# A change to a kernel

A Trainium2 kernel in Tile for eight cores. Each change is traced through the code before it is run; then its result is given, and at the end why.

## The inputs

From the reference program:

~~~python
kernel_name = 'mk_macaron_d1_jaxref_r8_beb9ea'
_drawn_inputs = setup_float32
def setup_float32(seed: int=0):
    np.random.seed(seed)
    _w = jnp.asarray
    def _L0_attn_setup():
        import jax, jax.numpy as jnp
        import numpy as np
        D_MODEL = 128
        N_HEAD = 16
        HEAD_DIM = D_MODEL // N_HEAD
        EPS = 1e-06
        B, T = (4, 128)
        def _eml(x, agg, eps=EPS):
            return jnp.log(jnp.abs(x) + eps) - jnp.log(agg + eps)
        def _split_heads(t):
            b, s, _ = t.shape
            return t.reshape(b, s, N_HEAD, HEAD_DIM).transpose(0, 2, 1, 3)
        key = jax.random.key(0)
        k0, k1, k2, k3 = jax.random.split(key, 4)
        x = jax.random.normal(k0, (B, T, D_MODEL), dtype=jnp.float32)
        bound = 0.1 / np.sqrt(D_MODEL)
        w_qkv = jax.random.uniform(k1, (3 * D_MODEL, D_MODEL), jnp.float32, -bound, bound)
        w_ky = jax.random.uniform(k2, (D_MODEL, D_MODEL), jnp.float32, -bound, bound)
        w_proj = jax.random.uniform(k3, (D_MODEL, D_MODEL), jnp.float32, -bound, bound)
        return {'x': x, 'w_qkv': w_qkv, 'w_ky': w_ky, 'w_proj': w_proj}
    _L0_attn_in = _L0_attn_setup()
    def _L0_ffn_setup():
        import jax, jax.numpy as jnp
        import numpy as np
        S, N, D, F, E = (256, 8, 128, 512, 8)
        STD = 0.02
        key = jax.random.key(0)
        ks = jax.random.split(key, 5)
        x = jax.random.normal(ks[0], (S, N, D), dtype=jnp.float32)
        Wg = jax.random.normal(ks[1], (E, D), dtype=jnp.float32) * STD
        W1 = jax.random.normal(ks[2], (E, F, D), dtype=jnp.float32) * STD
        b1 = jnp.zeros((E, F), dtype=jnp.float32)
        W2 = jax.random.normal(ks[3], (E, D, F), dtype=jnp.float32) * STD
        b2 = jnp.zeros((E, D), dtype=jnp.float32)
        return {'x': x, 'Wg': Wg, 'W1': W1, 'b1': b1, 'W2': W2, 'b2': b2}
    _L0_ffn_in = _L0_ffn_setup()
    _d = {'L0_attn_x': _L0_attn_in['x'], 'L0_attn_w_qkv': _L0_attn_in['w_qkv'], 'L0_attn_w_ky': _L0_attn_in['w_ky'], 'L0_attn_w_proj': _L0_attn_in['w_proj'], 'L0_ffn_Wg': _L0_ffn_in['Wg'], 'L0_ffn_W1': _L0_ffn_in['W1'], 'L0_ffn_b1': _L0_ffn_in['b1'], 'L0_ffn_W2': _L0_ffn_in['W2'], 'L0_ffn_b2': _L0_ffn_in['b2']}
    _x0 = _d['L0_attn_x']
    _d['L0_attn_x'] = jax.random.normal(jax.random.fold_in(jax.random.key(0), 1), (4, 512, 128), dtype=_x0.dtype)
    del _x0
    return _d
def setup_float32(seed=0):
    import zlib
    import numpy as np
    out = dict(_drawn_inputs(seed))
    spreads = {'L0_ffn_b1': (0.0, 0.8), 'L0_ffn_b2': (0.0, 0.457)}
    factors = {'L0_attn_w_qkv': 8.0,
     'L0_attn_w_ky': 8.0,
     'L0_attn_w_proj': 8.0,
     'L0_ffn_Wg': 2.965,
     'L0_ffn_W1': 5.925,
     'L0_ffn_W2': 5.367}
    for name, (base, spread) in spreads.items():
        noise = np.random.default_rng([zlib.crc32(name.encode()), seed]).standard_normal(out[name].shape)
        drawn = base * np.exp(spread * noise) if base else spread * noise
        out[name] = jnp.asarray(drawn.astype(out[name].dtype))
    for name, factor in factors.items():
        out[name] = (out[name] * factor).astype(out[name].dtype)
    return out
def setup_inputs():
    return {k: jnp.asarray(v).astype(jnp.bfloat16) for k, v in setup_float32(0).items()}
~~~

## The kernel

This version passes the check below. Parts that the changes do not touch are left out, as marked.

~~~python
import math
from concourse import mybir, bass
from concourse.libnrt import get_dma_mask_from_physical, logical_to_physical_core_id, PhysicalAddress
AF = mybir.ActivationFunctionType
ALU = mybir.AluOpType
AX = mybir.AxisListType
PSUM = bass.MemoryType.PSUM
BF = mybir.dt.bfloat16
F16 = mybir.dt.float16
F32 = mybir.dt.float32
I32 = mybir.dt.int32
U32 = mybir.dt.uint32
ET = mybir.EngineType
EPS = 1e-6
CM = 96
C1, C2 = 64, 80
def input_shard_spec():
    return {
        "L0_attn_x": (("core_a", "core_b"), "hbm", None),
        "L0_attn_w_ky": ("hbm", None),
# ... lines 21 to 26 left out
def peer(arm, r):
    ph = phys(arm, r)
    pa = PhysicalAddress.from_phys(ph)
    return dict(pid=pa.pnc, routing_id=arm.pa.rid, dma_engine_mask=get_dma_mask_from_physical(arm.pa.phys, ph))
# ... lines 31 to 40 left out
ABS.110 LN.102 PV.100 ABS.111 LN.110 PV.102 NA LN.111 PV.110 PV.111 NB
# ... lines 42 to 45 left out
def kernel(tc, ins, outs):
    nc = tc.nc
    with tc.sbuf_pool(name="cst", bufs=1) as cst, tc.sbuf_pool(name="wk", bufs=2) as wk, \
# ... lines 49 to 51 left out
        body(tc, nc, ins, outs, cst, wk, eb, gbp, pp, pp1)
def body(tc, nc, ins, outs, cst, wk, eb, gbp, pp, pp1):
    x = ins["L0_attn_x"]
    out = outs[0]
    ve, ac, te, gp = nc.vector, nc.scalar, nc.tensor, nc.gpsimd
    def big():
        return pp.tile([128, 2, 512], F32, name="big")
    def bank(n):
        return pp1.tile([128, 512], F32, name=n)
    W1 = cst.tile([128, 8, 512], BF, name="W1")
    W2 = cst.tile([128, 8, 512], BF, name="W2")
    xall = cst.tile([128, 2, 256], BF, name="xall")
    oall = cst.tile([128, 2, 2, 64], BF, name="oall")
    every = cst.tile([128, 8, 256], BF, name="every")
    w1n = cst.tile([128, 4, 128], BF, name="w1n")
    nc.sync.dma_start(out=w1n[:], in_=ins["L0_ffn_W1"][0].rearrange("(f c) d -> f c d", c=4))
    xb = cst.tile([128, 2, 128], BF, name="xb")
    nc.scalar.dma_start(out=xb[:], in_=x[0].rearrange("(p t) d -> p t d", t=2))
    ac.preload_act_table_set("natural_log_exp_and_others")
    wgn = cst.tile([8, 128], BF, name="wgn")
    nc.sync.dma_start(out=wgn[:], in_=ins["L0_ffn_Wg"][:, :])
    w2n = cst.tile([128, 512], BF, name="w2n")
    nc.sync.dma_start(out=w2n[:], in_=ins["L0_ffn_W2"][0])
    b1z = cst.tile([128, 512], BF, name="b1z")
    ysb = cst.tile([128, 8, 128], BF, name="ysb")
    b2z = cst.tile([8, 128], BF, name="b2z")
    wpn = cst.tile([128, 128], BF, name="wpn")
    wqn = cst.tile([64, 4, 128], BF, name="wqn")
    dif = cst.tile([128, 128], F32, name="dif")
    gp.iota(dif[:], pattern=[[1, 128]], base=0, channel_multiplier=-1, allow_small_or_imprecise_dtypes=True)
    ones = cst.tile([128, 256], BF, name="ones")
    ve.memset(ones[:], 1.0)
    ident = cst.tile([128, 128], BF, name="ident")
    ve.tensor_scalar(out=ident[:], in0=dif[:], scalar1=0.0, scalar2=None, op0=ALU.is_equal)
    with tc.collective(replica_groups=[list(range(8))],
                       shared_outs=[W1[:], W2[:], xall[:], oall[:], every[:]], sems=5) as cc:
        body2(tc, nc, ins, out, cst, wk, eb, gbp, pp, pp1, cc, locals())
def body2(tc, nc, ins, out, cst, wk, eb, gbp, pp, pp1, cc, L):
    W1, W2, xall, oall, every = (L[k] for k in ("W1", "W2", "xall", "oall", "every"))
    w1n, xb, wgn, w2n, b1z, b2z, ysb, wpn, wqn, dif, ones, ident = (L[k] for k in (
        "w1n", "xb", "wgn", "w2n", "b1z", "b2z", "ysb", "wpn", "wqn", "dif", "ones", "ident"))
    ve, ac, te, gp = nc.vector, nc.scalar, nc.tensor, nc.gpsimd
    def big():
        return pp.tile([128, 2, 512], F32, name="big")
    def bank(n):
        return pp1.tile([128, 512], F32, name=n)
    ve.memset(b1z[:], 0.0)
    for i in range(2):
        nc.sync.dma_start(out=b1z[32 * i:32 * i + 8, :], in_=ins["L0_ffn_b1"][:, :])
    indf = cst.tile([128, 8], F32, name="indf")
    for i in range(4):
        gp.iota(indf[32 * i:32 * i + 32], pattern=[[1, 8]], base=0, channel_multiplier=-1, allow_small_or_imprecise_dtypes=True)
    iota8 = cst.tile([128, 8], F32, name="iota8")
    gp.iota(iota8[:], pattern=[[1, 8]], base=0, channel_multiplier=0, allow_small_or_imprecise_dtypes=True)
# ... lines 106 to 116 stand in the diff
    ve.tensor_scalar(out=identf[:], in0=dif[:], scalar1=0.0, scalar2=None, op0=ALU.is_equal)
    stri = cst.tile([128, 128], BF, name="stri")
    ve.tensor_scalar(out=stri[:], in0=dif[:], scalar1=0.0, scalar2=None, op0=ALU.is_gt)
    ind = cst.tile([128, 8, C2], BF, name="ind")
    ve.tensor_scalar(out=ind[:], in0=indf[:].unsqueeze(2).to_broadcast([128, 8, C2]), scalar1=0.0, scalar2=None, op0=ALU.is_equal)
    base = {}
    for c in (C1, C2):
        base[c] = cst.tile([128, 2, 8], BF, name="base%d" % c)
        ve.tensor_scalar(out=base[c][:], in0=iota8[:].unsqueeze(1).to_broadcast([128, 2, 8]), scalar1=c / 128.0, scalar2=None, op0=ALU.mult)
    io16 = cst.tile([128, 8 * C2], F16, name="io16")
    id16 = cst.tile([128, 128], F16, name="id16")
    utri = cst.tile([128, 128], BF, name="utri")
    cmf = cst.tile([128, 128], F32, name="cmf")
    cmc = cst.tile([128, 128], I32, name="cmc")
    cmi = cst.tile([128, 512], I32, name="cmi")
    cm2 = cst.tile([128, 384], I32, name="cm2")
    def transposes(v, srcs, idn=ident, w=128):
        for i, s in enumerate(srcs):
            te.transpose(out=v[0:s.shape[1], i * w:i * w + s.shape[0]], in_=s, identity=idn[0:s.shape[0], 0:s.shape[0]])
    def warm(o, n, rhs):
        for _ in range(n):
            te.matmul(o, lhsT=ident[:], rhs=rhs, start=True, stop=True, skip_group_check=True)
    def bigbf():
        return big()[:].rearrange("p a b -> p (a b)").bitcast(BF)
    def ln_stats(src):
        mv = wk.tile([128, 2, 2], F32, name="mv")
        st = wk.tile([128, 2, 6], F32, name="st")
        for t in range(2):
            ve.bn_stats(out=st[:, t, :], in_=src[:, t, :])
        for t in range(2):
            ve.bn_aggr(out=mv[:, t, :], in_=st[:, t, :])
        rs = wk.tile([128, 2], F32, name="rs")
        ac.activation(out=rs[:], in_=mv[:, :, 1], func=AF.Ln, bias=epsc[:])
# ... lines 150 to 161 stand in the diff
            te.matmul(o, lhsT=ident[:], rhs=ones[:, 0:128], start=h is None, stop=True, skip_group_check=True)
    fill(15)
    v, va1 = bigbf(), bigbf()
    transposes(v, [w1n[:, c, :] for c in range(2)])
    transposes(va1, [w1n[:, c, :] for c in range(2, 4)])
    xT0 = cst.tile([128, 256], F32, name="xT0")
    v2 = bigbf()
    transposes(v2, [xb[:, t, :] for t in range(2)])
    w1t = cst.tile([128, 512], BF, name="w1t")
    w2t = cst.tile([128, 512], BF, name="w2t")
    wgt = cst.tile([128, 8], F32, name="wgt")
    wgf = cst.tile([8, 128], F32, name="wgf")
    wgm = cst.tile([8, 1], F32, name="wgm")
    ve.tensor_scalar(out=wgf[:], in0=wgn[:], scalar1=-1.0 / 128, scalar2=0.0, op0=ALU.mult, op1=ALU.add, accum_out=wgm[:])
    ac.activation(out=w1t[:, 0:256], in_=v[:, 0:256], func=AF.Copy)
    ve.tensor_copy(out=w1t[:, 256:512], in_=va1[:, 0:256])
    inc1 = cc.remote_dma_broadcast_einops(W1[:], w1t[:], remote_sem=cc.sems[0], repeat="R p f -> S p R f")
    ve.tensor_scalar(out=wgf[:], in0=wgn[:], scalar1=wgm[:], scalar2=None, op0=ALU.add)
    ac.activation(out=xT0[:], in_=v2[:, 0:256], func=AF.Copy)
    gp.memset(cmi[:], 0x7fffffff)
    gp.memset(cm2[:], 0x7fffffff)
    zer = cst.tile([128, 128], BF, name="zer")
    gp.memset(zer[:], 0.0)
    wpad = cst.tile([128, 3, 8, 32], BF, name="wpad")
    va = cst.tile([128, 4, 8, 9], BF, name="va")
    fill(6)
    wgp = bank("a")
    te.transpose(out=wgp[:, 0:8], in_=wgf[:], identity=identf[0:8, 0:8])
    fill(4)
    st0 = wk.tile([128, 2, 6], F32, name="st")
    ve.bn_stats(out=st0[:, 0, :], in_=xb[:, 0, :])
    ve.tensor_copy(out=wgt[:], in_=wgp[:, 0:8])
    ve.bn_stats(out=st0[:, 1, :], in_=xb[:, 1, :])
    mv0 = wk.tile([128, 2, 2], F32, name="mv")
    for t in range(2):
        ve.bn_aggr(out=mv0[:, t, :], in_=st0[:, t, :])
    ve.tensor_scalar(out=utri[:], in0=dif[:], scalar1=0.0, scalar2=None, op0=ALU.is_ge)
    ve.tensor_scalar(out=id16[:], in0=dif[:], scalar1=0.0, scalar2=None, op0=ALU.is_equal)
    ve.tensor_scalar(out=cmf[:], in0=utri[:], scalar1=-1.0, scalar2=None, op0=ALU.mult)
    ve.tensor_copy(out=io16[:], in_=iof[:])
    wgs = cst.tile([128, 2, 8], BF, name="wgs")
    ve.tensor_copy(out=wgs[:, 0, :], in_=wgt[:])
    ve.tensor_copy(out=cmc[:], in_=cmf[:])
    rs0 = wk.tile([128, 2], F32, name="rs")
    ac.activation(out=rs0[:], in_=mv0[:, :, 1], func=AF.Ln, bias=epsc[:])
    ac.activation(out=rs0[:], in_=rs0[:], func=AF.Exp, scale=-0.5)
    stats1 = (mv0, rs0)
    if True:
        def w2_transposes():
            v = bigbf()
            transposes(v, [w2n[:].rearrange("d (f c) -> d c f", c=4)[:, c, :] for c in range(4)])
            ac.activation(out=w2t[:], in_=v[:, 0:512], func=AF.Copy)
        def w2_broadcast():
            return cc.remote_dma_broadcast_einops(W2[:], w2t[:], remote_sem=cc.sems[1], repeat="R p f -> S p R f")
        def bias1(h, j, C):
            for c in range(4):
                for i in range(2):
                    r = slice(32 * i, 32 * i + 32)
                    te.matmul(h[:, i, c * C:(c + 1) * C], lhsT=b1z[r, :].rearrange("p (f c) -> p c f", c=4)[:, c, :], rhs=ind[r, 2 * j + i, 0:C],
                              start=(c == 0), stop=False, skip_group_check=True)
        def pre_bias(C):
            hs = [big(), big()]
            for j in range(2):
                bias1(hs[j], j, C)
            return hs
        def logits(xTt, C):
            lg, rk = bank("a"), bank("b")
            for t in range(2):
                te.matmul(lg[:, t * 8:t * 8 + 8], lhsT=xTt(t), rhs=wgt[:], start=(t == 0), stop=True, skip_group_check=True)
            te.matmul(rk[:, 0:16], lhsT=ones[:, 0:128], rhs=base[C][:].rearrange("p a b -> p (a b)"), start=True, stop=False, skip_group_check=True)
            return lg, rk
        def moe(src, xTt, dst, first, stats, hs, lr=None, make_src=None):
            C = C1 if first else C2
            NS = 8 * C
            H = NS // 2
            incw2 = None
            if first:
                lr = logits(xTt, C)
                w2_transposes()
            lg, rk = lr
            lz = lg
            if not first:
                lz = wk.tile([128, 16], F32, name="lz")
                ac.activation(out=lz[:], in_=lg[:, 0:16], func=AF.Copy)
            mx = wk.tile([128, 2, 8], F32, name="mx")
            ix = wk.tile([128, 2, 8], U32, name="ix")
            oh = wk.tile([128, 2, 8], BF, name="oh")
            xn = wk.tile([128, 2, 128], BF, name="xn")
            def norm(t, eng):
                eng.tensor_scalar(out=xn[:, t, :], in0=src[:, t, :], scalar1=mv[:, t, 0:1], scalar2=rs[:, t:t + 1], op0=ALU.subtract, op1=ALU.mult)
            if first:
                mv, rs = stats
                hs = [big()]
# ... lines 255 to 261 stand in the diff
                ve.max_index(out=ix[:, t, :], in_max=mx[:, t, :], in_values=lg[:, t * 8:t * 8 + 8])
            ve.tensor_tensor(out=oh[:], in0=iota8[:].unsqueeze(1).to_broadcast([128, 2, 8]), in1=ix[:, :, 0:1].to_broadcast([128, 2, 8]), op=ALU.is_equal)
            z = wk.tile([128, 2, 8], F32, name="zl")
            sl = wk.tile([128, 2], F32, name="sl")
            jk = wk.tile([128, 2, 8], F32, name="jk")
# ... lines 267 to 272 stand in the diff
                ac.preload_act_table_set("gelu_and_others")
            def slots():
                for t in range(2):
                    ve.scalar_tensor_tensor(out=jk[:, t, :], in0=rk[:, t * 8:t * 8 + 8], scalar=1.0, in1=oh[:, t, :], op0=ALU.mult, op1=ALU.mult, accum_out=sl[:, t:t + 1])
            def place(i):
                for t in range(2):
                    ve.tensor_scalar(out=P[:, t, i * H:(i + 1) * H], in0=io16[:, i * H:(i + 1) * H], scalar1=sl[:, t:t + 1], scalar2=None, op0=ALU.is_equal)
# ... lines 280 to 285 stand in the diff
                make_src()
            te.matmul(rk[:, 0:8], lhsT=stri[:], rhs=oh[:, 0, :], start=False, stop=False, skip_group_check=True)
            te.matmul(rk[:, 8:16], lhsT=ones[:, 0:128], rhs=oh[:, 0, :], start=False, stop=False, skip_group_check=True)
            te.matmul(rk[:, 8:16], lhsT=stri[:], rhs=oh[:, 1, :], start=False, stop=False, skip_group_check=True)
            for t in range(2):
                te.matmul(rk[:, 16:24], lhsT=ones[:, 0:128], rhs=oh[:, t, :], start=False, stop=True, skip_group_check=True)
            if first:
                hs.append(big())
# ... lines 294 to 310 stand in the diff
                mv = wk.tile([128, 2, 2], F32, name="mv")
                st = wk.tile([128, 2, 6], F32, name="st")
                for t in range(2):
                    ve.bn_stats(out=st[:, t, :], in_=src[:, t, :])
# ... lines 315 to 325 stand in the diff
                ve.scalar_tensor_tensor(out=nb[:], in0=mv[:, 1, 0:1], scalar=-1.0, in1=rs[:, 1:2], op0=ALU.mult, op1=ALU.mult)
                ac.activation(out=xn[:, 1, :], in_=src[:, 1, :], func=AF.Identity, bias=nb[:], scale=rs[:, 1:2])
                norm(0, ve)
                zops(gp)
            place(1)
            xdp = [bank("b"), big()]
            X = lambda i: xdp[0] if i == 0 else xdp[1][:, 0, :]
            for i in range(2):
                for t in range(2):
                    te.matmul(X(i)[:, 0:H], lhsT=xn[:, t, :], rhs=P[:, t, i * H:(i + 1) * H], start=(t == 0), stop=(t == 1))
            xd = wk.tile([128, 2, H], BF, name="xd")
            for i in range(2):
                for q in range(2):
                    o, w = xd[:, i, q * 2 * C:(q + 1) * 2 * C], X(i)[:, q * 2 * C:(q + 1) * 2 * C]
                    if i == 0 or not first:
                        ve.tensor_copy(out=o, in_=w)
                    else:
# ... lines 343 to 350 stand in the diff
                cc.wait_inc(cc.sems[1], incw2, acquire=[W2[:]])
            gs = []
            def mat1(j):
                if j >= 2:
                    hs.append(big())
                    bias1(hs[j], j, C)
                for i in range(2):
                    e = 2 * j + i
                    for c in range(4):
                        te.matmul(hs[j][:, i, c * C:(c + 1) * C], lhsT=W1[:, e, c * 128:(c + 1) * 128], rhs=xdf[:, e * C:(e + 1) * C],
                                  start=False, stop=(c == 3), skip_group_check=True)
                g = gbp.tile([128, 2, 4 * C], BF, name="g")
                if j == 3:
                    for i in range(2):
                        ac.activation(out=g[:, i, :], in_=hs[j][:, i, 0:4 * C], func=AF.Gelu)
                else:
                    ac.activation(out=g[:], in_=hs[j][:, :, 0:4 * C], func=AF.Gelu)
                gs.append(g)
            def mat2(j, i, o, own=False):
# ... lines 370 to 389 stand in the diff
            ve.reciprocal(out=pr[:], in_=pr[:])
            mat1(1)
            mat1(2)
            mat1(3)
            rv = nc.values_load(ci[0:1, 0:1], engines=(ET.PE, ET.Activation, ET.DVE), min_val=0, max_val=256)
            def copy(on_ve, o, i):
                if on_ve:
# ... lines 397 to 416 stand in the diff
                ohf = wk.tile([128, 2, 8], F32, name="ohf")
                ve.tensor_copy(out=ohf[:], in_=oh[:])
                vo = bigbf()
                transposes(vo, [oh[:, t, :] for t in range(2)])
                ohT = wk.tile([8, 256], BF, name="ohT")
                ve.tensor_copy(out=ohT[:], in_=vo[0:8, 0:256])
                vx = bigbf()
                xm = wk.tile([128, 2, 8, 128], BF, name="xm")
                for t in range(2):
                    for e in range(8):
                        ve.tensor_scalar(out=xm[:, t, e, :], in0=xn[:, t, :], scalar1=ohf[:, t, e:e + 1], scalar2=None, op0=ALU.mult)
                transposes(vx, [xm[:, t, e, :] for e in range(8) for t in range(2)])
                xmT = wk.tile([128, 8, 256], BF, name="xmT")
                ve.tensor_copy(out=xmT[:].rearrange("p a b -> p (a b)"), in_=vx[:, 0:2048])
                h = big()
                for c in range(4):
                    o = h[:, c // 2, (c % 2) * 256:(c % 2) * 256 + 256]
                    te.matmul(o, lhsT=b1z[0:8, :].rearrange("p (f c) -> p c f", c=4)[:, c, :], rhs=ohT[:], start=(c % 2 == 0), stop=False, skip_group_check=True)
                    for e in range(8):
# ... lines 436 to 442 stand in the diff
                    te.matmul(bs[:, t * 128:(t + 1) * 128], lhsT=ohT[:, t * 128:(t + 1) * 128], rhs=b2z[:], start=(t == 0), stop=True, skip_group_check=True)
                ve.tensor_copy(out=acc[:].rearrange("p a b -> p (a b)"), in_=bs[:, 0:256])
                for t in range(2):
                    y = big()
                    for c in range(4):
                        for k in range(2):
                            te.matmul(y[:, k, :], lhsT=g[:, c, t * 128:(t + 1) * 128], rhs=W2[:, 4 * k:4 * k + 4, c * 128:(c + 1) * 128],
                                      start=(c == 0), stop=(c == 3))
                    for e in range(8):
                        ve.scalar_tensor_tensor(out=acc[:, t, :], in0=y[:, e // 4, (e % 4) * 128:(e % 4) * 128 + 128], scalar=ohf[:, t, e:e + 1],
                                                in1=acc[:, t, :], op0=ALU.mult, op1=ALU.add)
                    ve.scalar_tensor_tensor(out=dst[:, t, :], in0=acc[:, t, :], scalar=pr[:, t:t + 1], in1=src[:, t, :], op0=ALU.mult, op1=ALU.add)
        x1 = cst.tile([128, 2, 128], F32, name="x1")
        moe(xb, lambda t: xT0[:, t * 128:(t + 1) * 128], x1, True, stats1, None)
        v = bigbf()
        transposes(v, [wqn[:, i, :] for i in range(4)])
        wv = cst.tile([128, 64], BF, name="wv")
        for i, j in ((0, 0), (3, 2), (1, 1)):
            ac.activation(out=wpad[:, j, :, 0:8], in_=v[:, i * 128:i * 128 + 64].rearrange("p (h j) -> p h j", j=8), func=AF.Copy)
        v2 = bigbf()
        transposes(v2, [wpn[:]])
        wpt = cst.tile([128, 128], BF, name="wpt")
        mv = wk.tile([128, 2, 2], F32, name="mv")
        st = wk.tile([128, 2, 6], F32, name="st")
        rs = wk.tile([128, 2], F32, name="rs")
        xn = wk.tile([128, 2, 128], BF, name="xn")
        xnT = cst.tile([128, 256], BF, name="xnT")
        xnTr = xnT[:].rearrange("d (p t) -> d t p", t=2)
        for t in range(2):
            ve.bn_stats(out=st[:, t, :], in_=x1[:, t, :])
            ve.bn_aggr(out=mv[:, t, :], in_=st[:, t, :])
            ac.activation(out=rs[:, t:t + 1], in_=mv[:, t, 1:2], func=AF.Ln, bias=epsc[:])
            ac.activation(out=rs[:, t:t + 1], in_=rs[:, t:t + 1], func=AF.Exp, scale=-0.5)
        for t in range(2):
            ve.tensor_scalar(out=xn[:, t, :], in0=x1[:, t, :], scalar1=mv[:, t, 0:1], scalar2=rs[:, t:t + 1], op0=ALU.subtract, op1=ALU.mult)
        fill(16)
        v0, v1 = bank("a")[:].bitcast(BF), bigbf()
        transposes(v0, [xn[:, 0, :]])
        ac.activation(out=xnTr[:, 0, :], in_=v0[:, 0:128], func=AF.Copy)
        transposes(v1, [xn[:, 1, :]])
        ve.tensor_copy(out=xnTr[:, 1, :], in_=v1[:, 0:128])
# ... lines 484 to 488 left out
        ac.activation(out=wv[:], in_=v[:, 256:320], func=AF.Copy)
        ac.activation(out=wpt[:], in_=v2[:, 0:128], func=AF.Copy)
        v = big()
        x1T = cst.tile([128, 256], F32, name="x1T")
        for t in range(2):
            te.transpose(out=v[:, 0, t * 128:(t + 1) * 128], in_=x1[:, t, :], identity=identf[:])
        ac.activation(out=x1T[:], in_=v[:, 0, 0:256], func=AF.Copy)
        ve.tensor_tensor(out=wgs[:, 1, :], in0=wgt[:], in1=wgs[:, 0, :], op=ALU.subtract)
        for o in (cmi[:, 0:128], cm2[:, 0:128], cm2[:, 256:384]):
            ve.tensor_tensor(out=o, in0=o, in1=cmc[:], op=ALU.bitwise_and)
        wpp = bank("b")
        wps = cst.tile([128, 2, 8], BF, name="wps")
        for i in range(2):
            te.matmul(wpp[:, 0:8], lhsT=wpn[:], rhs=wgs[:, i, :], start=(i == 0), stop=(i == 1))
        ve.tensor_copy(out=wps[:, 0, :], in_=wpp[:, 0:8])
        ve.tensor_tensor(out=wps[:, 1, :], in0=wpp[:, 0:8], in1=wps[:, 0, :], op=ALU.subtract)
        xa = xall[:].rearrange("p a b -> p (a b)")
        scale = 1.0 / math.sqrt(8.0)
# ... lines 507 to 509 left out
        def proj(o, j, s):
            te.matmul(o, lhsT=wpad[:, j, 4 * s:4 * s + 4, :].rearrange("p a b -> p (a b)"), rhs=xa, start=True, stop=True)
# ... lines 512 to 514 left out
        e15 = math.exp(15.0)
# ... lines 516 to 524 left out
        def scores(c, lhs, rhs):
            s, pr, kk = c
            p = big()
            for kt, col, n in KT[kk]:
                for m in range(2):
                    hh = 2 * pr + m
                    te.matmul(p[:, m, col:col + n], lhsT=lhs[32 * hh:32 * hh + 32, s, kt * 128:(kt + 1) * 128],
                              rhs=rhs[32 * hh:32 * hh + 32, s, kt * 128:512], start=(col == 0), stop=True, skip_group_check=True)
            return p
        def diag(t, kk):
            if kk < 2:
                gp.affine_select(out=t[:, :, 0:128], in_=t[:, :, 0:128], compare_op=ALU.is_ge, fill=0.0, base=0,
                                 pattern=[[0, 2], [1, 128]], channel_multiplier=-1)
            else:
                dv = t[:].rearrange("p m (b c) -> p m b c", b=2)[:, :, :, 0:128]
                gp.affine_select(out=dv, in_=dv, compare_op=ALU.is_ge, fill=0.0, base=0,
                                 pattern=[[0, 2], [0, 2], [1, 128]], channel_multiplier=-1)
# ... lines 542 to 549 left out
        def t_EX(c):
            n = WD[c[2]]
            R['e', c] = e = eb.tile([128, 2, 512], BF, name="e")
            ac.activation(out=e[:, :, 0:n], in_=R['ly', c][:, :, 0:n], func=AF.Exp)
        def t_CLIP(c):
            n = WD[c[2]]
            e = R['e', c]
            eng = gp if key(c) in CLIP_POOL else ve
# ... lines 558 to 560 left out
        def t_AGG(c):
            s, pr, kk = c
            for m, kt, qt, col in blocks(c):
                o = 288 + s * 16 + qt * 4 + 2 * pr + m
                te.matmul(R['av'][:, o:o + 1], lhsT=R['e', c][:, m, col:col + 128], rhs=ones[:, 0:1], start=False, stop=(kk == 2), skip_group_check=True)
        def recips(s, h):
            ag = R['av'][:, 288 + 16 * s:304 + 16 * s].rearrange("p (a b) -> p a b", a=4)[:, :, h]
            ve.tensor_scalar(out=c1[:, s, :, h], in0=ag, scalar1=3 * EPS, scalar2=None, op0=ALU.add)
            ve.tensor_scalar(out=c0[:, :, s, h], in0=ag, scalar1=2 * EPS, scalar2=None, op0=ALU.add)
            ve.reciprocal(out=c1[:, s, :, h], in_=c1[:, s, :, h])
        def spread(eng, s, qt, h, n):
            eng.tensor_copy(out=cbx[:, s, qt, h], in_=c1[:, s, qt, h].unsqueeze(3).to_broadcast([128, 4, n, 32]))
# ... lines 573 to 579 left out
        def t_CX1():
            spread(gp, 1, slice(0, 4), slice(0, 4), 4)
        def spread_t(s, h, rows):
            R['ct', s] = ct = bank("a")
            for qt in range(4):
                te.matmul(ct[rows, qt * 128:(qt + 1) * 128], lhsT=cbx[:, s, qt, h, :].rearrange("p a b -> p (a b)"),
                          rhs=ident[:], start=(qt == 0), stop=True, skip_group_check=True)
# ... lines 587 to 591 left out
        def t_CB(g):
            s, pr = g
            h = slice(64 * pr, 64 * pr + 64)
            ve.tensor_tensor(out=qc[h, s, :], in0=qT[h, s, :], in1=R['ct', s][h, :], op=ALU.mult)
        def t_CB1():
            ve.tensor_tensor(out=qc[:, 1, :], in0=qT[:, 1, :], in1=R['ct', 1][:, :], op=ALU.mult)
        def t_Z(c):
            R['zp', c] = scores(c, kT, qc)
        def t_ABS(c):
# ... lines 601 to 604 left out
            if key(c) in ABS_ACT:
                ac.activation(out=z[:, :, 0:n], in_=zp[:, :, 0:n], func=AF.Abs)
            else:
                msk = (cmi[:, 0:n] if kk < 2 else cm2[:]).unsqueeze(1).to_broadcast([128, 2, n])
# ... lines 609 to 611 left out
        def t_LN(c):
            n = WD[c[2]]
            R['w', c] = w = gbp.tile([128, 2, 512], BF, name="w")
            ac.activation(out=w[:, :, 0:n], in_=R['z', c][:, :, 0:n], func=AF.Ln, bias=1.0)
        def t_PV(c):
            s, pr, kk = c
            for m, kt, qt, col in blocks(c):
                h = 4 * s + 2 * pr + m
                first = False
                if h < 6:
                    o = R['av'][:, qt * 72 + h * 9:qt * 72 + h * 9 + 9]
                else:
                    if 'av2' not in R:
                        R['av2'] = bank("a")
                        first = True
                    o = R['av2'][:, qt * 18 + m * 9:qt * 18 + m * 9 + 9]
                te.matmul(o, lhsT=R['w', c][:, m, col:col + 128], rhs=va[:, kt, h, :], start=first, stop=(kk == 2), skip_group_check=True)
        def evac(n, o, i):
            if n in EVAC_ACT:
                ac.activation(out=o, in_=i, func=AF.Copy)
            else:
                ve.tensor_copy(out=o, in_=i)
        def t_PQ0():
            R['pq0'] = bank("a")
            proj(R['pq0'][:], 0, 0)
        def t_PY0():
            R['py0'] = bank("b")
            proj(R['py0'][:], 2, 0)
        def t_Q0():
            ac.activation(out=qT[:, 0, :], in_=R['pq0'][:], func=AF.Copy, scale=scale)
# ... lines 642 to 645 left out
        def t_PQ1():
            R['pq1'] = big()
            proj(R['pq1'][:, 0, :], 0, 1)
        def t_PY1():
            R['py1'] = big()
            proj(R['py1'][:, 0, :], 2, 1)
        def t_Q1():
            if 'Q1' in EVAC_ACT:
                ac.activation(out=qT[:, 1, :], in_=R['pq1'][:, 0, :], func=AF.Copy, scale=scale)
            else:
                ve.tensor_scalar(out=qT[:, 1, :], in0=R['pq1'][:, 0, :], scalar1=scale, scalar2=None, op0=ALU.mult)
        def t_KY1():
            evac('KY1', kyT[:, 1, :], R['py1'][:, 0, :])
        def t_PK(s):
            R['pk', s] = big()
# ... lines 661 to 663 left out
        def t_V():
            R['av'] = bank("b")
            te.matmul(R['av'][:, 0:320], lhsT=zer[:], rhs=xa[:, 0:320], start=True, stop=False, skip_group_check=True)
            R['pv'] = p = bank("a")
            for t in range(4):
                te.matmul(p[:, t * 64:(t + 1) * 64], lhsT=xa[:, t * 128:(t + 1) * 128], rhs=wv[:], start=(t == 0), stop=True, skip_group_check=True)
        def t_VA():
            ve.tensor_copy(out=va[:, :, :, 0:8].rearrange("p a b c -> p (a b) c"), in_=R['pv'][:, 0:256].rearrange("p (a c) -> p a c", c=8))
        def t_CUM():
            R['pc'] = pc = bank("a")
            for qt in range(4):
                for kt in range(qt + 1):
                    te.matmul(pc[:, qt * 72:(qt + 1) * 72], lhsT=utri[:] if kt == qt else ones[:, 0:128], rhs=va[:, kt].rearrange("p a b -> p (a b)"),
                              start=(qt == 0 and kt == 0), stop=(kt == qt), skip_group_check=True)
        def t_CUMV():
            evac('CUMV', cum[:].rearrange("p a b c -> p (a b c)"), R['pc'][:, 0:288])
        def t_DR():
            ve.reciprocal(out=c0[:].rearrange("p a b c -> p (a b c)"), in_=c0[:].rearrange("p a b c -> p (a b c)"))
        def t_DL():
            ac.activation(out=dl[:], in_=c0[:].rearrange("p a b c -> p (a b c)"), func=AF.Ln, scale=EPS, bias=1.0)
        def t_ND():
            gp.tensor_tensor(out=nd[:].rearrange("p a b c -> p (a b) c"), in0=cum[:].rearrange("p a b c -> p (a b) c"),
                             in1=dl[:].unsqueeze(2).to_broadcast([128, 32, 9]), op=ALU.mult)
            gp.tensor_scalar(out=nd[:, :, :, 8], in0=nd[:, :, :, 8], scalar1=EPS, scalar2=None, op0=ALU.add)
        osb = cst.tile([128, 4, 8, 8], BF, name="osb")
        rd = cst.tile([128, 4, 8], F32, name="rd")
        def finish(h, n, av):
            ve.tensor_tensor(out=nd[:, :, h, :], in0=nd[:, :, h, :], in1=av, op=ALU.add)
            ve.reciprocal(out=rd[:, :, h], in_=nd[:, :, h, 8])
            ve.tensor_tensor(out=osb[:, :, h, :], in0=nd[:, :, h, 0:8], in1=rd[:, :, h].unsqueeze(3).to_broadcast([128, 4, n, 8]), op=ALU.mult)
        def t_NA():
            finish(slice(0, 6), 6, R['av'][:, 0:288].rearrange("p (a b c) -> p a b c", a=4, b=8)[:, :, 0:6, :])
        def t_NB():
            finish(slice(6, 8), 2, R['av2'][:, 0:72].rearrange("p (a b c) -> p a b c", a=4, b=2))
        fns = {k[2:]: f for k, f in locals().items() if k.startswith('t_')}
        lastpv = [i for i, n in enumerate(ORDER) if n[:2] == 'PV'][-4:]
        fb = None
        for i, n in enumerate(ORDER):
            f, _, a = n.partition('.')
            a = tuple(int(d) for d in a)
            fns[f](*((a[0],) if len(a) == 1 else (a,) if a else ()))
            if i in lastpv:
                fb = fb or big()
                for _ in range(4):
                    te.matmul(fb[:, 0, 0:128], lhsT=ident[:], rhs=ones[:, 0:128], start=True, stop=True, skip_group_check=True)
        for arm in tc.SwitchCoreId([ET.Pool], n=512):
            r = arm.logical % 8
            for d in (r ^ 1, r):
                for i in range(2):
# ... lines 713 to 718 stand in the diff
        transposes(v, [oall[:, t].rearrange("p a b -> p (a b)") for t in range(2)])
        oT = wk.tile([128, 256], BF, name="oT")
        ve.tensor_copy(out=oT[:], in_=v[:, 0:256])
        oTr = oT[:].rearrange("d (p t) -> d t p", t=2)
        for t in range(2):
            for i in range(2):
                te.matmul(lr[0][:, t * 8:t * 8 + 8], lhsT=oTr[:, t, :], rhs=wps[:, i, :], start=False, stop=True, skip_group_check=True)
        p = big()
        for t in range(2):
            te.matmul(p[:, 1, t * 128:(t + 1) * 128], lhsT=oTr[:, t, :], rhs=wpt[:], start=(t == 0), stop=True, skip_group_check=True)
        x2 = cst.tile([128, 2, 128], F32, name="x2")
        def make_x2():
            ve.tensor_tensor(out=x2[:], in0=x1[:], in1=p[:, 1, 0:256].rearrange("p (t d) -> p t d", t=2), op=ALU.add)
        x3 = cst.tile([128, 2, 128], BF, name="x3")
        moe(x2, None, x3, False, None, hs, lr, make_x2)
        inc5 = cc.remote_dma_broadcast_einops(every[:], x3[:].rearrange("p a b -> p (a b)"), remote_sem=cc.sems[4], repeat="R p f -> S p R f")
        cc.wait_inc(cc.sems[4], inc5, acquire=[every[:]])
    nc.sync.dma_start(out=out[:, :, :].rearrange("b s d -> (b s) d").rearrange("(r p t) d -> p r (t d)", r=8, t=2), in_=every[:])
~~~

## The check

Each version is built for the chip and then run in the instruction-level simulator with its race detector on. The run must end, and the outputs must be finite and agree with the reference within bounds. A version can fail by a data race, a semaphore race, a deadlock, NaN or inf, wrong values, a read of memory that it has not written, or a refusal by the build. The simulator fills memory that was never written with NaN and refuses most reads of bytes that still belong to an earlier tile. Tile gives a tile its slot at its first write; tiles of one tag take their slots in the order in which the code first writes them, while other ready work may be reordered; a deadlock over slots is found when the kernel is built.

## Change 1, to the kernel above

~~~diff
--- before.py
+++ after.py
@@ -106,11 +106,17 @@
     iof = cst.tile([128, 8 * C2], F32, name="iof")
     gp.iota(iof[:], pattern=[[1, 8 * C2]], base=0, channel_multiplier=0, allow_small_or_imprecise_dtypes=True)
     pidx = {}
-    for c in (C1, C2):
+    pidx[C1] = cst.tile([128, 4], F32, name="pidx64")
+    gp.iota(pidx[C1][:], pattern=[[2 * C1, 4]], base=0, channel_multiplier=1, allow_small_or_imprecise_dtypes=True)
+    for c in (C2,):
         pidx[c] = cst.tile([128, 8], F32, name="pidx%d" % c)
         gp.memset(pidx[c][:], -1.0)
         gp.iota(pidx[c][0:c], pattern=[[c, 8]], base=0, channel_multiplier=1, allow_small_or_imprecise_dtypes=True)
         gp.iota(pidx[c][CM:CM + 1], pattern=[[c, 8]], base=C2, channel_multiplier=0, allow_small_or_imprecise_dtypes=True)
+    etile = cst.tile([128, 16], F32, name="etile")
+    mhalf = cst.tile([128, 2], F32, name="mhalf")
+    gp.memset(etile[:], math.e)
+    gp.memset(mhalf[:], -0.5)
     epsc = cst.tile([128, 1], F32, name="epsc")
     ve.memset(epsc[:], 1e-5)
     identf = cst.tile([128, 128], F32, name="identf")
@@ -150,12 +156,6 @@
         ac.activation(out=rs[:], in_=rs[:], func=AF.Exp, scale=-0.5)
         return mv, rs
     nc.sync.dma_start(out=wpn[:], in_=ins["L0_attn_w_proj"][:, :])
-    nc.sync.dma_start(out=wqn[:, 3, :], in_=ins["L0_attn_w_ky"][:, :])
-    nc.sync.dma_start(out=b2z[:], in_=ins["L0_ffn_b2"][:, :])
-    pid = nc.sync.partition_id()
-    half = pid % 2
-    nc.sync.dma_start(out=wqn[:, 0:3, :],
-                      in_=ins["L0_attn_w_qkv"][:, :].rearrange("(b h r) d -> r b h d", b=3, h=2)[:, :, bass.ds(half, 1), :].squeeze(2))
     def fill(n, h=None):
         o = bank("b")[:, 0:128] if h is None else h[:, 0, 384:512]
         for _ in range(n):
@@ -255,7 +255,7 @@
                 bias1(hs[0], 0, C)
                 fill(6, hs[0])
             else:
-                fill(4, hs[0])
+                fill(7, hs[0])
             for t in range(2):
                 ve.max(out=mx[:, t, :], in_=lg[:, t * 8:t * 8 + 8])
             for t in range(2):
@@ -267,6 +267,12 @@
             P = wk.tile([128, 2, NS], BF, name="P")
             se = wk.tile([128, 2], F32, name="se")
             def zops(eng):
+                if not first:
+                    for t in range(2):
+                        gp.tensor_scalar(out=z[:, t, :], in0=lz[:, t * 8:t * 8 + 8], scalar1=mx[:, t, 0:1], scalar2=rs[:, t:t + 1], op0=ALU.subtract, op1=ALU.mult)
+                    zf = z[:].rearrange("p a b -> p (a b)")
+                    gp.tensor_tensor(out=zf, in0=etile[:], in1=zf, op=ALU.pow)
+                    return
                 for t in range(2):
                     eng.tensor_scalar(out=z[:, t, :], in0=lz[:, t * 8:t * 8 + 8], scalar1=mx[:, t, 0:1], scalar2=rs[:, t:t + 1], op0=ALU.subtract, op1=ALU.mult)
                 ac.activation(out=z[:], in_=z[:], func=AF.Exp)
@@ -280,6 +286,17 @@
             if first:
                 norm(0, gp)
                 incw2 = w2_broadcast()
+                gp.memset(wqn[0:1, 3, 0:2], 0.0)
+                gp.memset(b2z[0:1, 0:2], 0.0)
+                gp.memset(ysb[64:CM].rearrange("p a b -> p (a b)"), 0.0)
+                gp.memset(wqn[0:1, 0:3, 0:2], 0.0)
+                nc.sync.dma_start(out=wqn[:, 3, :], in_=ins["L0_attn_w_ky"][:, :])
+                nc.sync.dma_start(out=b2z[:], in_=ins["L0_ffn_b2"][:, :])
+                pid = nc.sync.partition_id()
+                half = pid % 2
+                nc.sync.dma_start(out=wqn[:, 0:3, :],
+                                  in_=ins["L0_attn_w_qkv"][:, :].rearrange("(b h r) d -> r b h d", b=3, h=2)[:, :, bass.ds(half, 1), :].squeeze(2))
+                nc.sync.dma_start(out=ysb[CM:CM + 1], in_=ins["L0_ffn_b2"][:, :].unsqueeze(0))
                 zops(ve)
                 norm(1, ve)
             else:
@@ -294,17 +311,20 @@
                 bias1(hs[1], 1, C)
                 fill(7, hs[0])
             else:
-                fill(8, hs[0])
+                fill(11, hs[0])
             slots()
             cm = wk.tile([128, 1], F32, name="cm")
             ve.tensor_reduce(out=cm[:], in_=rk[:, 16:24], axis=AX.X, op=ALU.max)
-            slb = wk.tile([128, 2, CM + 1], F16, name="slb")
-            gp.tensor_scalar(out=slb[:, :, CM], in0=ix[:, :, 0], scalar1=float(C), scalar2=float(C2), op0=ALU.mult, op1=ALU.add)
-            gp.tensor_copy(out=slb[:, :, 0:CM], in_=sl[:].unsqueeze(2).to_broadcast([128, 2, CM]))
+            NR = 2 * C if first else CM + 1
+            NB = 2 * C if first else CM
+            slb = wk.tile([128, 2, NR], F16, name="slb%d" % C)
+            if not first:
+                gp.tensor_scalar(out=slb[:, :, CM], in0=ix[:, :, 0], scalar1=float(C), scalar2=float(C2), op0=ALU.mult, op1=ALU.add)
+            gp.tensor_copy(out=slb[:, :, 0:NB], in_=sl[:].unsqueeze(2).to_broadcast([128, 2, NB]))
             s16 = wk.tile([128, 256], F16, name="s16")
             def slot_rows(bc):
                 for t in range(2):
-                    te.matmul(bc[0:CM + 1, t * 128:(t + 1) * 128], lhsT=slb[:, t, :], rhs=id16[:], start=(t == 0), stop=True, skip_group_check=True)
+                    te.matmul(bc[0:NR, t * 128:(t + 1) * 128], lhsT=slb[:, t, :], rhs=id16[:], start=(t == 0), stop=True, skip_group_check=True)
             if first:
                 place(0)
             else:
@@ -315,11 +335,11 @@
                 for t in range(2):
                     ve.bn_aggr(out=mv[:, t, :], in_=st[:, t, :])
                 rs = wk.tile([128, 2], F32, name="rs")
-                ac.activation(out=rs[:], in_=mv[:, :, 1], func=AF.Ln, bias=epsc[:])
-                ac.activation(out=rs[:], in_=rs[:], func=AF.Exp, scale=-0.5)
+                gp.tensor_scalar(out=rs[:], in0=mv[:, :, 1], scalar1=1e-5, scalar2=None, op0=ALU.add)
+                gp.tensor_tensor(out=rs[:], in0=rs[:], in1=mhalf[:], op=ALU.pow)
                 bc = bank("b")
                 slot_rows(bc)
-                fill(4, hs[0])
+                fill(9, hs[0])
                 ac.activation(out=s16[0:CM + 1, :], in_=bc[0:CM + 1, 0:256], func=AF.Copy)
                 place(0)
                 nb = wk.tile([128, 1], F32, name="nb")
@@ -343,8 +363,6 @@
                         ac.activation(out=o, in_=w, func=AF.Copy)
             xdf = xd[:].rearrange("p a b -> p (a b)")
             if first:
-                gp.memset(ysb[64:CM].rearrange("p a b -> p (a b)"), 0.0)
-                nc.sync.dma_start(out=ysb[CM:CM + 1], in_=ins["L0_ffn_b2"][:, :].unsqueeze(0))
                 gp.memset(wpad[:].rearrange("p a b c -> p (a b c)"), 0.0)
                 gp.memset(va[:].rearrange("p a b c -> p (a b c)"), 1.0)
                 cc.wait_inc(cc.sems[0], inc1, acquire=[W1[:]])
@@ -370,20 +388,30 @@
                 for c in range(4):
                     te.matmul(o, lhsT=gs[j][:, i, c * C:(c + 1) * C], rhs=W2[:, 2 * j + i, c * 128:(c + 1) * 128], start=(c == 0 and (own or i == 0)), stop=(c == 3),
                               skip_group_check=True)
-            def comb(cb, e):
-                for t in range(2):
-                    te.matmul(cb[:, t * 128:(t + 1) * 128], lhsT=PT[0:CM + 1, e, t * 128:(t + 1) * 128], rhs=ysb[0:CM + 1, e, :],
-                              start=(e == 0 and t == 0), stop=(e == 7), skip_group_check=True)
+            def mat2_pair(j, o):
+                for c in range(4):
+                    for i in range(2):
+                        te.matmul(o[C * i:C * i + C, 0:128], lhsT=gs[j][:, i, c * C:(c + 1) * C], rhs=W2[:, 2 * j + i, c * 128:(c + 1) * 128],
+                                  start=(c == 0), stop=(c == 3), skip_group_check=True)
+            def comb(cb, e, y):
+                for t in range(2):
+                    te.matmul(cb[:, t * 128:(t + 1) * 128], lhsT=PT[0:NR, e, t * 128:(t + 1) * 128], rhs=y[0:NR, e, :],
+                              start=(e == 0 and t == 0), stop=(e == NG - 1 and not first), skip_group_check=True)
             mat1(0)
             if first:
                 bc = bank("a")
                 slot_rows(bc)
-                ve.tensor_copy(out=s16[0:CM + 1, :], in_=bc[0:CM + 1, 0:256])
+                ve.tensor_copy(out=s16[:], in_=bc[:, 0:256])
+                vo = bank("b")[:].bitcast(BF)
+                transposes(vo, [oh[:, t, :] for t in range(2)])
+                ohT = wk.tile([8, 256], BF, name="ohT1")
+                ac.activation(out=ohT[:], in_=vo[0:8, 0:256], func=AF.Copy)
             ci = wk.tile([128, 1], I32, name="ci")
             ve.tensor_copy(out=ci[:], in_=cm[:])
-            PT = wk.tile([128, 8, 256], BF, name="PT")
-            for e in range(8):
-                ve.tensor_scalar(out=PT[0:CM + 1, e, :], in0=s16[0:CM + 1, :], scalar1=pidx[C][0:CM + 1, e:e + 1], scalar2=None, op0=ALU.is_equal)
+            NG = 4 if first else 8
+            PT = wk.tile([128, NG, 256], BF, name="PT%d" % NG)
+            for e in range(NG):
+                ve.tensor_scalar(out=PT[0:NR, e, :], in0=s16[0:NR, :], scalar1=pidx[C][0:NR, e:e + 1], scalar2=None, op0=ALU.is_equal)
             pr = wk.tile([128, 2], F32, name="pr")
             ve.tensor_reduce(out=se[:], in_=z[:], axis=AX.X, op=ALU.add)
             ve.tensor_scalar(out=pr[:], in0=se[:], scalar1=2.0, scalar2=None, op0=ALU.mult)
@@ -397,20 +425,31 @@
                     ve.tensor_copy(out=o, in_=i)
                 else:
                     ac.activation(out=o, in_=i, func=AF.Copy)
-            ys = [bank("a"), bank("b"), big()[:, 0, :]]
-            for j in range(3):
+            if first:
+                y64 = cst.tile([128, 4, 128], BF, name="y64")
+                for j in range(4):
+                    o = bank("ab"[j]) if j < 2 else big()[:, 0, :]
+                    mat2_pair(j, o)
+                    copy(j % 2 == 1, y64[:, j, :], o[:, 0:128])
+                ac.preload_act_table_set("natural_log_exp_and_others")
+                yc = bank("b")
+                for e in range(4):
+                    comb(yc, e, y64)
+                for t in range(2):
+                    te.matmul(yc[:, t * 128:(t + 1) * 128], lhsT=ohT[:, t * 128:(t + 1) * 128], rhs=b2z[:], start=False, stop=True, skip_group_check=True)
+            else:
+                ys = [bank("a"), bank("b"), big()[:, 0, :]]
+                for j in range(3):
+                    for i in range(2):
+                        mat2(j, i, ys[j][0:C, i * 128:(i + 1) * 128])
+                    copy(j % 2 == 1, ysb[0:C, 2 * j:2 * j + 2, :].rearrange("p a b -> p (a b)"), ys[j][0:C, 0:256])
+                y3 = [big()[:, 0, :], bank("a")]
                 for i in range(2):
-                    mat2(j, i, ys[j][0:C, i * 128:(i + 1) * 128])
-                copy(j % 2 == 1, ysb[0:C, 2 * j:2 * j + 2, :].rearrange("p a b -> p (a b)"), ys[j][0:C, 0:256])
-            y3 = [big()[:, 0, :], bank("a")]
-            for i in range(2):
-                mat2(3, i, y3[i][0:C, 0:128], True)
-                copy(i == 0, ysb[0:C, 6 + i, :], y3[i][0:C, 0:128])
-            if first:
-                ac.preload_act_table_set("natural_log_exp_and_others")
-            yc = bank("b")
-            for e in range(8):
-                comb(yc, e)
+                    mat2(3, i, y3[i][0:C, 0:128], True)
+                    copy(i == 0, ysb[0:C, 6 + i, :], y3[i][0:C, 0:128])
+                yc = bank("b")
+                for e in range(8):
+                    comb(yc, e, ysb)
             for t in range(2):
                 ve.scalar_tensor_tensor(out=dst[:, t, :], in0=yc[:, t * 128:(t + 1) * 128], scalar=pr[:, t:t + 1], in1=src[:, t, :], op0=ALU.mult, op1=ALU.add)
             with tc.If(rv > C, preferred_fallthrough_block=False):
@@ -436,7 +475,8 @@
                         te.matmul(o, lhsT=W1[:, e, c * 128:(c + 1) * 128], rhs=xmT[:, e, :], start=False, stop=(e == 7), skip_group_check=True)
                 g = gbp.tile([128, 4, 256], BF, name="gd", bufs=1)
                 ac.activation(out=g[:].rearrange("p a b -> p (a b)"), in_=h[:].rearrange("p a b -> p (a b)"), func=AF.Gelu)
-                ac.preload_act_table_set("natural_log_exp_and_others")
+                if first:
+                    ac.preload_act_table_set("natural_log_exp_and_others")
                 bs = bank("a")
                 acc = wk.tile([128, 2, 128], F32, name="acc")
                 for t in range(2):
@@ -713,6 +753,7 @@
                     cc.remote_dma(oall[:, i, r & 1, :], osb[:, 2 * (d & 1) + i].rearrange("p a b -> p (a b)"),
                                   remote_sem=cc.sems[3], **peer(arm, d))
             cc.wait_inc(cc.sems[3], 2 * incs(arm, (r, r ^ 1)), acquire=[oall[:]])
+        ac.preload_act_table_set("gelu_and_others")
         hs = pre_bias(C2)
         lr = logits(lambda t: x1T[:, t * 128:(t + 1) * 128], C2)
         v = bigbf()
~~~

### Trace

1. The diff, in order.
   - `pidx[C1]` becomes a [128,4] iota. `pidx[C2]` is unchanged. New constants are `etile` [128,16] and `mhalf` [128,2].
   - The loads of `wqn` and `b2z` leave the prologue.
   - `fill` counts in the second pass go 4→7, 8→11 and 4→9.
   - `zops` in the second pass uses GpSimd `pow`.
   - Four GpSimd memsets, then the loads of `wqn`, `b2z` and `ysb` row 96, come after `w2_broadcast`.
   - `slb` becomes `slb64`/`slb80` of width `NR` (128 or 97).
   - `rs` in the second pass comes from GpSimd `pow`.
   - `mat2_pair`, a new `comb`, `ohT1`, `PT4`/`PT8`, `y64`, and a bias matmul on `b2z` in the first pass.
   - Table preloads move: one becomes conditional, and one comes before the second pass.

2. Does the new index pair slots with rows? `pidx[C1]` holds 128*e + p for e = 0..3. The slot of a token is `base` plus rank. `base` sums 128 copies of expert*64/128, an exact bf16 half, so it is 64*expert. Expert 0 rank 0 gives 0, so group 0, row 0. Expert 3 rank 5 gives 197 = 128*1 + 69. Expert 7 rank 63 gives 511 = 128*3 + 127. `mat2_pair` puts expert 2j+i in rows 64*i to 64*i+63 of group j, so expert 3 lies in group 1 from row 64, and rank 5 is row 69. It matches. fp16 holds these integers exactly; the largest possible, 448+255 = 703, does too. Ranks of 64 or more alias another row, but `tc.If(rv > C` recomputes `dst`.

3. Are all rows of `slb64` and `s16` written? `NB` = `NR` = 128 in the first pass, so the one copy fills the tile. `slot_rows` then writes `bc[0:128, 0:256]`, and `s16[:]` copies 128 rows. In the second pass columns 0..95 and column 96 make 97, and the ACT copy reads `0:CM + 1`. `PT` reads `0:NR`, 128 and 97 respectively. No unwritten row is read.

4. `mat2_pair` interleaves two open groups in one bank: c=0,i=0 starts rows 0-63, then c=0,i=1 starts rows 64-127, both with start set. Does the second clear the first? The Trainium skill's PSUM page says a starting matmul clears its bank only on the quadrants that it writes, and that groups in different quadrants are independent. Rows 0-63 are quadrants 0 and 1, rows 64-127 are 2 and 3. Contraction is 128 for both, so the row tile is the same and only the column tile differs. The sums for c = 1..3 add correctly. The copy reads all 128 rows, all written.

5. `yc` in the first pass: e=0,t=0 starts and clears the bank; e=0,t=1 has start False and overwrites columns 128-255, whose bits are clear; e=1..3 add. Then `ohT` (8 rows) by `b2z` adds the expert bias with start False and stop True. Expert order is rows 0..7 in both. The stop flag in `comb` is suppressed when `first`, consistent with the later matmul. `pr` scales output plus bias together, as the former row 96 did.

6. Who writes `ohT`? `transposes(vo, ...)` puts two [8,128] blocks at columns 0-127 and 128-255 in bf16, as `oh` is bf16. ACT copies `vo[0:8, 0:256]`. The later `ohT = wk.tile` inside the If rebinds after the last use. Closed.

7. Slot order for tag "b" in the first pass: `rk`, `xdp[0]`, `vo`, `o` at j=1, `yc`. `vo` comes after `mat1(0)`, which needs `xd` and hence the reads of `xdp[0]`. `o` at j=1 waits for the ACT copy of `vo`, which waits on the transposes. `yc` waits for the DVE copy at j=1. Tag "a": `lg`, `bc`, `o` at j=0; `s16` frees `bc`. The two "big" tiles at j=2,3 follow `hs[3]`, and are freed by gelus and copies ahead of them. No cycle shows.

8. Moved loads: `wqn` is first read by `transposes(v, [wqn[:, i, :]...` after the first pass, `b2z` by the bias matmul in it. Could a tiny memset land after the DMA and zero data? Each memset touches bytes inside the later DMA's range, so Tile orders the write pair. `wqn[0:1, 3, 0:2]` and `wqn[0:1, 0:3, 0:2]` both precede their DMAs in code. Whole tiles are then covered: columns 3 and 0:3, all 64 rows. `half` is still defined before its sole printed use.

9. `ysb` in the second pass: rows 0..79 copied, rows 80..95 zeroed by the memset of 64:96, row 96 by DMA. `PT8` reads 0..96; rows 80..95 of `pidx80` are -1 and match no slot. The first pass no longer writes `ysb`, and nothing printed there reads it.

10. GpSimd operands: `lz`, `mx`, `rs`, `z`, `mv`, `etile`, `mhalf` are all SBUF, so the no-PSUM rule holds. `z` = e to the power (lz − mx)*rs, at most 1. `rs` is (var + 1e-5)^-0.5 with a positive base, so finite. `zops(gp)` comes after `rs` is assigned, in the same scope. Consecutive GpSimd instructions work on the same partitions, so the cross-core warning does not apply. The Trainium skill does not say whether `pow` is offered for a two-tensor instruction there; the shapes and dtypes agree, [128,16] with [128,16] and [128,2] with [128,2].

11. Fills write `hs[0][:, 0, 384:512]` without start. The second pass uses columns 0..319 and reads `0:4 * C`, so the extra trips touch unread columns, and `hs[0]` is still live before its gelu.

12. Tables: after `gelu_and_others` is preloaded the second pass uses Gelu, Copy and Identity, with Ln and Exp gone from it. In the If, the conditional preload changes only cost. The skill says that the back end places loads before activations that need one.

13. Space growth: `PT4` 2×2048 B, `y64` 1024 B, the wider `slb` pair, `ohT1` and small constants, about 8 KiB. The printed big tiles stay far from the limit, though the total cannot be formed.

14. Forecast: nothing met is a fault. The riskiest new access is the pair of interleaved groups in `mat2_pair`, closed by `o[C * i:C * i + C, 0:128]` with C = 64 on quadrant borders. What remains is whether the builder takes `pow` on that engine. A pass is expected.

Verdict before the run: it passes the check (chance of passing: 82 in 100).

### Result

The version passed the check.

## Why change 1 passed

A near version read memory that it had not written, or went out of bounds:

~~~text
concourse.bass_interp.WorkerFailure: Worker process crashed during simulation: 3 (exit code 1), 5 (exit code 1), 6 (exit code 1), 7 (exit code 1)
Worker 3 raised RuntimeError: Attempt to read data for psum tensor a_455 (id: 19) accessed memory that's potentially conflicting with
- a_373 (line 97, id: 15)
~~~

From that version to this one:

~~~diff
--- before.py
+++ after.py
@@ -393,5 +393,5 @@
                     for i in range(2):
                         te.matmul(o[C * i:C * i + C, 0:128], lhsT=gs[j][:, i, c * C:(c + 1) * C], rhs=W2[:, 2 * j + i, c * 128:(c + 1) * 128],
-                                  start=(c == 0 and i == 0), stop=(c == 3), skip_group_check=True)
+                                  start=(c == 0), stop=(c == 3), skip_group_check=True)
             def comb(cb, e, y):
                 for t in range(2):
~~~

The easiest place to break is `mat2_pair`, which opens two accumulation groups in one bank: `o[C * i:C * i + C, 0:128]` with `C` = 64 puts i=0 on rows 0–63 and i=1 on rows 64–127. The line that keeps it right is `start=(c == 0)`, so each group starts its own rows.

The rule is the Trainium skill's PSUM page. A starting matmul clears written-bits over its bank only on the 32-partition quadrants it writes, and a matmul without start adds wherever a bit is still set. Rows 0–63 are quadrants 0 and 1, rows 64–127 are quadrants 2 and 3. Neither start disturbs the other group, and neither can stand in for the other.

The near version had `start=(c == 0 and i == 0)`. Its i=1 group never cleared quadrants 2 and 3, so its first matmul accumulated onto what an earlier "a" tile had left. The message fits this: a read for `a_455` met bytes that conflict with `a_373`. The message names no instruction; likely `a_455` is `o` at j=0, from `bank("ab"[j])`, and `a_373` an earlier holder of that tag, perhaps `bc`, which wrote all 128 rows. By the same page a chip would add onto stale values there without an error (not run).

The trace in hindsight. Step 4 decided it: it named the two interleaved groups and closed them by the quadrant rule, the place where the near version failed. Step 13 is false in its sum, "about 8 KiB": `PT4` adds 4096 bytes, `y64`, `ohT1` and the `slb` pair 1024 bytes each, and the constants under 100, so about 7.1 KiB; the finding stands. Step 9 is false where it says that the first pass no longer writes `ysb`: its expert outputs now go to `y64`, but `gp.memset(ysb[64:CM]...` and the load of `ysb[CM:CM + 1]` still stand under `if first:`. They supply the rows that the second pass reads, so its finding stands too. The pass settles the doubt of step 10 for build and simulator: `pow` as a two-tensor GpSimd instruction is accepted there. It also settles step 13's unformed space total.

To carry over. When two accumulation groups are packed into one PSUM bank on different partitions, check for each 32-partition quadrant that its own first matmul carries start; a start on other quadrants does not clear it.
